# A change to a kernel

A Trainium2 kernel in Tile for eight cores. Each change is traced through the code before it is run; then its result is given, and at the end why.

## The inputs

From the reference program:

~~~python
kernel_name = 'mk_conv_attn_hybrid_d2_conv_nchw512_r2_44bffa'
~~~

The reference program's inputs, by name, type and shape, before any split over the cores:

~~~text
x: bfloat16 [4, 256, 32, 32]
L0_conv_wq: bfloat16 [32, 256]
L0_conv_wk: bfloat16 [32, 256]
L0_conv_wv: bfloat16 [256, 256]
L0_conv_gamma: bfloat16 [1]
L1_attn_gn_scale: bfloat16 [256]
L1_attn_gn_bias: bfloat16 [256]
L1_attn_w_qkv: bfloat16 [256, 768]
L1_attn_b_qkv: bfloat16 [768]
L1_attn_w_proj: bfloat16 [256, 256]
L1_attn_b_proj: bfloat16 [256]
L1_ffn_Wr: bfloat16 [256, 8]
L1_ffn_br: bfloat16 [8]
L1_ffn_W1: bfloat16 [8, 256, 1024]
L1_ffn_b1: bfloat16 [8, 1024]
L1_ffn_W2: bfloat16 [8, 1024, 256]
L1_ffn_b2: bfloat16 [8, 256]
~~~

## The kernel

This version passes the check below.

~~~python
import numpy as np
from contextlib import ExitStack
from concourse import mybir, bass
from concourse.libnrt import PhysicalAddress, get_dma_mask_from_physical, logical_to_physical_core_id
from concourse.kernels.custom_comms.operand import DstId, remote_transfer
F32 = mybir.dt.float32
BF = mybir.dt.bfloat16
I32 = mybir.dt.int32
I16 = mybir.dt.int16
A = mybir.ActivationFunctionType
ALU = mybir.AluOpType
AX = mybir.AxisListType
PSUM = bass.MemoryType.PSUM
ET = mybir.EngineType
NG = 2
TG = 256
CAP = 64
NS = 8 * CAP
SAFE = 80.0
def input_shard_spec():
    return {"x": (("core_a", "core_b"), None, None, None)}
def bc(ap, axis, n):
    u = ap.unsqueeze(axis)
    shp = list(u.shape)
    shp[axis] = n
    return u.to_broadcast(shp)
def phys_of(arm, logical):
    return logical_to_physical_core_id(logical, arm.node_id_4, trn_type="TRN2")
def send(arm, dst_phys, remote_sem, src, dst, one=False):
    pa = PhysicalAddress.from_phys(dst_phys)
    mask = get_dma_mask_from_physical(arm.pa.phys, dst_phys)
    return remote_transfer(
        dst_ids=[DstId(rid=pa.rid, pnc=pa.pnc)],
        dma_engine_mask=mask & -mask if one else mask,
        remote_sem=remote_sem.sem, src=src, dst=dst)
def n_engines(src_phys, dst_phys):
    return bin(get_dma_mask_from_physical(src_phys, dst_phys)).count("1")
def kernel(tc, ins, outs):
    nc = tc.nc
    ins = {k: v[tuple(slice(None) for _ in v.shape)] for k, v in ins.items()}
    pid = nc.sync.partition_id()
    half = pid % 2
    GROUP = [list(range(8))]
    with ExitStack() as es:
        cp = es.enter_context(tc.tile_pool(name="const", bufs=1))
        wk = es.enter_context(tc.tile_pool(name="work", bufs=2))
        pp = es.enter_context(tc.tile_pool(name="pbuf", bufs=4))
        l0cm = tc.tile_pool(name="l0", bufs=1)
        lp = l0cm.__enter__()
        psS = es.enter_context(tc.tile_pool(name="psS", bufs=2, space=PSUM))
        psA = es.enter_context(tc.tile_pool(name="psA", bufs=2, space=PSUM))
        psG = es.enter_context(tc.tile_pool(name="psG", bufs=2, space=PSUM))
        es.enter_context(tc.manual_schedule(engines={ET.PE, ET.Activation, ET.DVE, ET.SP}))
        def S():
            return psS.tile([128, 2, 512], F32, name="S", tag="S")
        def ACC():
            return psA.tile([128, 512], F32, name="acc", tag="acc")
        def GEN(shape, dt=F32):
            return psG.tile(shape, dt, name="gen", tag="gen")
        cols = [0.0]
        def mm(out, lhsT, rhs, **kw):
            n = 1
            for d in rhs.shape[1:]:
                n *= d
            cols[0] += n * rhs.shape[0] / 128
            nc.tensor.matmul(out, lhsT, rhs, **kw)
        nc.scalar.preload_act_table_set("natural_log_exp_and_others")
        wqk_sb = cp.tile([64, 256], BF, name="wqk_sb")
        nc.scalar.dma_start(out=wqk_sb[0:32], in_=ins["L0_conv_wq"])
        nc.scalar.dma_start(out=wqk_sb[32:64], in_=ins["L0_conv_wk"])
        x_sb = lp.tile([128, 2, 1024], BF, name="x_sb")
        xs = ins["x"][0].rearrange("(t p) h w -> p t (h w)", p=128)
        nc.sync.dma_start(out=x_sb[:, :, 0:512], in_=xs[:, :, bass.ds(half * 512, 512)])
        nc.sync.dma_start(out=x_sb[:, :, 512:1024], in_=xs[:, :, bass.ds(512 - half * 512, 512)])
        wv_sb = cp.tile([128, 2, 256], BF, name="wv_sb")
        nc.sync.dma_start(out=wv_sb[:], in_=ins["L0_conv_wv"].rearrange("(t p) c -> p t c", p=128))
        gam = cp.tile([128, 1], BF, name="gam")
        nc.scalar.dma_start(out=gam[:], in_=ins["L0_conv_gamma"].unsqueeze(0).to_broadcast([128, 1]))
        wqkv_sb = lp.tile([128, 2, 768], BF, name="wqkv_sb")
        nc.sync.dma_start(out=wqkv_sb[:], in_=ins["L1_attn_w_qkv"].rearrange("(t p) c -> p t c", p=128))
        gns = cp.tile([128, 2], BF, name="gns")
        gnb = cp.tile([128, 2], BF, name="gnb")
        nc.sync.dma_start(out=gns[:], in_=ins["L1_attn_gn_scale"].rearrange("(t p) -> p t", p=128))
        nc.sync.dma_start(out=gnb[:], in_=ins["L1_attn_gn_bias"].rearrange("(t p) -> p t", p=128))
        bq_sb = cp.tile([1, 768], BF, name="bq_sb")
        nc.sync.dma_start(out=bq_sb[:], in_=ins["L1_attn_b_qkv"].unsqueeze(0))
        wp_sb = cp.tile([128, 2, 256], BF, name="wp_sb")
        nc.sync.dma_start(out=wp_sb[:], in_=ins["L1_attn_w_proj"].rearrange("(t p) c -> p t c", p=128))
        bp_sb = cp.tile([1, 256], BF, name="bp_sb")
        nc.sync.dma_start(out=bp_sb[:], in_=ins["L1_attn_b_proj"].unsqueeze(0))
        br_sb = cp.tile([1, 8], BF, name="br_sb")
        nc.sync.dma_start(out=br_sb[:], in_=ins["L1_ffn_br"].unsqueeze(0))
        wr_sb = cp.tile([128, 2, 8], BF, name="wr_sb")
        nc.sync.dma_start(out=wr_sb[:], in_=ins["L1_ffn_Wr"].rearrange("(t p) c -> p t c", p=128))
        b1_sb = cp.tile([8, 1024], BF, name="b1_sb")
        nc.sync.dma_start(out=b1_sb[:], in_=ins["L1_ffn_b1"])
        b2bc = cp.tile([128, 4, 256], BF, name="b2bc")
        for r in range(2):
            nc.sync.dma_start(out=b2bc[64 * r:64 * r + 64], in_=ins["L1_ffn_b2"].rearrange("(p r) c -> r p c", r=2)[r].unsqueeze(0).to_broadcast([64, 4, 256]))
        W1 = [cp.tile([128, 2, 1024], BF, name=f"w1_{e}") for e in range(8)]
        W2 = [cp.tile([128, 8, 256], BF, name=f"w2_{e}") for e in range(8)]
        def load_w1(e):
            nc.sync.dma_start(out=W1[e][:], in_=ins["L1_ffn_W1"][e].rearrange("(t p) h -> p t h", p=128))
        def load_w2(e):
            nc.sync.dma_start(out=W2[e][:], in_=ins["L1_ffn_W2"][e].rearrange("(t p) c -> p t c", p=128))
        NEARLY = 5
        for e in range(NEARLY):
            load_w1(e)
        jmp = cp.tile([128, 128], F32, name="jmp")
        nc.gpsimd.iota(jmp[:], pattern=[[1, 128]], base=0, channel_multiplier=-1, allow_small_or_imprecise_dtypes=True)
        warm = cp.tile([128, 512], BF, name="warm")
        nc.vector.memset(warm[:], 0.0)
        onesb = cp.tile([128, 128], BF, name="onesb")
        nc.vector.memset(onesb[:], 1.0)
        quart = cp.tile([128, 1], BF, name="quart")
        nc.vector.memset(quart[:], 0.125)
        eps5 = cp.tile([128, 1], F32, name="eps5")
        nc.vector.memset(eps5[:], 1e-5)
        identb = cp.tile([128, 128], BF, name="identb")
        nc.vector.tensor_scalar(identb[:], jmp[:], 0.0, None, op0=ALU.is_equal)
        identf = cp.tile([128, 128], F32, name="identf")
        nc.vector.tensor_scalar(identf[:], jmp[:], 0.0, None, op0=ALU.is_equal)
        v0 = lp.tile([128, 8, 257], BF, name="v0")
        nc.gpsimd.memset(v0[:, :, 256:257], 1.0)
        mhalf = cp.tile([128, 2], F32, name="mhalf")
        nc.gpsimd.memset(mhalf[:], -0.5)
        jg = cp.tile([128, 16, 8], I32, name="jg")
        nc.gpsimd.iota(jg[:], pattern=[[8, 16], [0, 8]], base=0, channel_multiplier=-1)
        jgf = cp.tile([128, 128], F32, name="jgf")
        nc.gpsimd.tensor_copy(jgf[:], jg[:].rearrange("p a b -> p (a b)"))
        U = cp.tile([128, 128], BF, name="U")
        nc.gpsimd.tensor_scalar(U[:], jmp[:], 0.0, None, op0=ALU.is_gt)
        v1 = cp.tile([128, 8, 8, 33], BF, name="v1")
        nc.gpsimd.memset(v1[:, :, :, 32:33], 1.0)
        g1 = cp.tile([128, 128], F32, name="g1")
        nc.gpsimd.tensor_scalar(g1[:], jgf[:], 0.0, 1.0 / 8192, op0=ALU.is_le, op1=ALU.mult)
        g2 = cp.tile([128, 128], F32, name="g2")
        nc.gpsimd.tensor_scalar(g2[:], jgf[:], -8.0, None, op0=ALU.is_gt)
        Gm = cp.tile([128, 128], F32, name="Gm")
        nc.gpsimd.tensor_tensor(Gm[:], g1[:], g2[:], op=ALU.mult)
        hm2 = cp.tile([128, 2], F32, name="hm2")
        nc.gpsimd.memset(hm2[:], 0.0)
        for q4 in range(4):
            nc.gpsimd.memset(hm2[32 * q4:32 * q4 + 32, q4 % 2:q4 % 2 + 1], 1.0)
        gnsf = cp.tile([128, 2], F32, name="gnsf")
        nc.gpsimd.tensor_copy(gnsf[:], gns[:])
        wru = lp.tile([128, 2, 3, 256], BF, name="wru")
        for k in range(2):
            nc.gpsimd.tensor_copy(wru[:, k].rearrange("p t (h d) -> p t h d", h=8), wqkv_sb[:, k].rearrange("p (h t d) -> p t h d", h=8, t=3))
        bq3 = cp.tile([1, 3, 256], BF, name="bq3")
        nc.gpsimd.tensor_copy(bq3[:].rearrange("p t (h d) -> p t h d", h=8), bq_sb[:].rearrange("p (h t d) -> p t h d", h=8, t=3))
        iot = cp.tile([128, NS], I16, name="iot")
        nc.gpsimd.iota(iot[:], pattern=[[1, NS]], base=1, channel_multiplier=0)
        eid = cp.tile([128, 8], F32, name="eid")
        nc.gpsimd.iota(eid[:], pattern=[[1, 8]], base=0, channel_multiplier=0, allow_small_or_imprecise_dtypes=True)
        off2 = cp.tile([128, 2, 8], F32, name="off2")
        nc.gpsimd.iota(off2[:], pattern=[[0, 2], [CAP, 8]], base=1, channel_multiplier=0, allow_small_or_imprecise_dtypes=True)
        pw = S()
        def dummy(n, i=0, w=512):
            for _ in range(n):
                mm(pw[:, i, 0:w], warm[:, 0:128], warm[:, 0:w], start=True, stop=True, skip_group_check=True)
        dummy(5)
        pt = GEN([128, 2, 64], BF)
        for k in range(2):
            nc.tensor.transpose(pt[:, k], wqk_sb[:, k * 128:(k + 1) * 128], identb[0:64, 0:64])
        wqT = cp.tile([128, 2, 4, 32], BF, name="wqT")
        wkT = cp.tile([128, 2, 4, 32], BF, name="wkT")
        nc.vector.tensor_copy(wkT[:], bc(pt[:, :, 32:64], 2, 4))
        nc.vector.tensor_copy(wqT[:], bc(pt[:, :, 0:32], 2, 4))
        dummy(2)
        qT0 = lp.tile([128, 1024], BF, name="qT0")
        kT0 = lp.tile([128, 512], BF, name="kT0")
        gk0 = ACC()
        for k in range(2):
            mm(gk0[:], wkT[:, k].rearrange("p a b -> p (a b)"), x_sb[:, k, 0:512], start=(k == 0), stop=(k == 1))
        gq0 = ACC()
        for k in range(2):
            mm(gq0[:], wqT[:, k].rearrange("p a b -> p (a b)"), x_sb[:, k, 0:512], start=(k == 0), stop=(k == 1))
        nc.scalar.copy(kT0[:], gk0[:])
        for h in range(2):
            nc.vector.tensor_copy(qT0[:, h * 256:(h + 1) * 256], gq0[:, h * 256:(h + 1) * 256])
        pt2 = GEN([128, 2, 256], BF)
        for k in range(2):
            for o in range(2):
                nc.tensor.transpose(pt2[:, k, o * 128:(o + 1) * 128], wv_sb[:, o, k * 128:(k + 1) * 128], identb[:])
        wvT = cp.tile([128, 2, 256], BF, name="wvT")
        nc.scalar.copy(wvT[:], pt2[:])
        gq1 = GEN([128, 512])
        for k in range(2):
            mm(gq1[:], wqT[:, k].rearrange("p a b -> p (a b)"), x_sb[:, k, 512:1024], start=(k == 0), stop=(k == 1))
        gamf = cp.tile([128, 1], F32, name="gamf")
        nc.vector.tensor_copy(gamf[:], gam[:])
        nc.vector.tensor_copy(qT0[:, 512:1024], gq1[:])
        def l0_scores(ip):
            s = S()
            for r in range(2):
                ib = 2 * ip + r
                rg = 32 * (ib % 4)
                mm(s[:, r], qT0[rg:rg + 32, ib * 128:(ib + 1) * 128], kT0[rg:rg + 32, :], start=True, stop=True)
            return s
        def l0_v(ip):
            g = GEN([128, 2, 256])
            for r in range(2):
                ib = 2 * ip + r
                for k in range(2):
                    mm(g[:, r], x_sb[:, k, ib * 128:(ib + 1) * 128], wvT[:, k], start=(k == 0), stop=(k == 1))
            nc.vector.tensor_scalar(v0[:, 2 * ip:2 * ip + 2, 0:256], g[:], gamf[:], None, op0=ALU.mult)
        P0 = [pp.tile([128, 2, 512], BF, name="P", tag="P") for _ in range(4)]
        os_ = [ACC(), ACC()]
        def l0_exp(ip, s):
            nc.scalar.activation(P0[ip][:], s[:], A.Exp)
        def l0_pv(jb, ip):
            for r in range(2):
                ib = 2 * ip + r
                mm(os_[jb][:, 0:257], P0[ip][:, r, jb * 128:(jb + 1) * 128], v0[:, ib], start=(ib == 0), stop=(ib == 7))
        s0 = l0_scores(0)
        l0_exp(0, s0)
        l0_v(0)
        s1 = l0_scores(1)
        l0_exp(1, s1)
        l0_v(1)
        s2 = l0_scores(2)
        l0_exp(2, s2)
        l0_pv(0, 0)
        l0_pv(1, 0)
        l0_v(2)
        s3 = l0_scores(3)
        l0_exp(3, s3)
        l0_pv(0, 1)
        l0_pv(1, 1)
        l0_v(3)
        l0_pv(0, 2)
        l0_pv(1, 2)
        xT = lp.tile([128, 4, 256], BF, name="xT")
        g = GEN([128, 4, 256], BF)
        for r in range(4):
            for k in range(2):
                nc.tensor.transpose(g[:, r, k * 128:(k + 1) * 128], x_sb[:, k, r * 128:(r + 1) * 128], identb[:])
        nc.scalar.copy(xT[:], g[:])
        l0_pv(0, 3)
        l0_pv(1, 3)
        os_ += [GEN([128, 512]), GEN([128, 512])]
        for jb in (2, 3):
            for ip in range(4):
                l0_pv(jb, ip)
        t0 = lp.tile([128, 4, 256], F32, name="t0")
        t1b = lp.tile([128, 4, 256], BF, name="t1b")
        sqt = lp.tile([128, 4, 256], BF, name="sqt")
        base = cp.tile([128, 4, 256], F32, name="base")
        junk = lp.tile([128, 256], BF, name="junk")
        sm, ss, den, deni, mean, msq, var, rl, rs, nm2, r1 = ([lp.tile([128, 2], F32, name=f"{n}{i}") for i in range(2)] for n in (
            "sm", "ss", "den", "deni", "mean", "msq", "var", "rl", "rs", "nm2", "r1"))
        def den_of(jb):
            i, c = jb // 2, slice(jb % 2, jb % 2 + 1)
            nc.vector.tensor_scalar(den[i][:, c], os_[jb][:, 256:257], 1e-30, None, op0=ALU.max)
        def rec_of(jb):
            i, c = jb // 2, slice(jb % 2, jb % 2 + 1)
            nc.vector.reciprocal(deni[i][:, c], den[i][:, c])
        def t0_of(jb):
            i, c = jb // 2, slice(jb % 2, jb % 2 + 1)
            nc.vector.scalar_tensor_tensor(t0[:, jb], os_[jb][:, 0:256], deni[i][:, c], xT[:, jb], op0=ALU.mult, op1=ALU.add, accum_out=sm[i][:, c])
        def sq_of(jb):
            i, c = jb // 2, slice(jb % 2, jb % 2 + 1)
            nc.scalar.activation(junk[:], t0[:, jb], A.Square, accum_out=ss[i][:, c])
        def mean_of(i):
            nc.vector.tensor_scalar(mean[i][:], sm[i][:], 1.0 / 256, None, op0=ALU.mult)
        def msq_of(i):
            nc.vector.tensor_tensor(msq[i][:], mean[i][:], mean[i][:], op=ALU.mult)
        def var_of(i):
            nc.vector.scalar_tensor_tensor(var[i][:], ss[i][:], 1.0 / 256, msq[i][:], op0=ALU.mult, op1=ALU.subtract)
        def rs_of(i):
            nc.scalar.activation(rl[i][:], var[i][:], A.Ln, bias=eps5[:])
            nc.scalar.activation(rs[i][:], rl[i][:], A.Exp, scale=-0.5)
        def t1_of(jb):
            i, c = jb // 2, slice(jb % 2, jb % 2 + 1)
            nc.vector.tensor_scalar(t1b[:, jb], t0[:, jb], mean[i][:, c], rs[i][:, c], op0=ALU.subtract, op1=ALU.mult)
        def sqt_of(jb):
            nc.vector.tensor_tensor(sqt[:, jb], t1b[:, jb], t1b[:, jb], op=ALU.mult)
        pw = S()
        cst = S()
        pm = cst[:, 0, 0:16]
        pb = cst[:, 0, 16:22]
        pwr = cst[:, 0, 32:48].rearrange("p (k e) -> p k e", k=2)
        for k in range(2):
            mm(pm[:, 0:8], onesb[:], wr_sb[:, k], start=(k == 0), stop=(k == 1), skip_group_check=True)
        mm(pm[:, 8:16], onesb[0:1, :], br_sb[:], start=True, stop=True, skip_group_check=True)
        dummy(2)
        for g in range(2):
            for t in range(3):
                c = 3 * g + t
                for k in range(2):
                    mm(pb[:, c:c + 1], wru[:, k, t, g * 128:(g + 1) * 128], gnb[:, k:k + 1], start=(k == 0), stop=False, skip_group_check=True)
                mm(pb[:, c:c + 1], bq3[0:1, t, g * 128:(g + 1) * 128], onesb[0:1, 0:1], start=False, stop=True, skip_group_check=True)
        dummy(3)
        den_of(0)
        den_of(1)
        rec_of(0)
        rec_of(1)
        t0_of(0)
        sq_of(0)
        t0_of(1)
        sq_of(1)
        den_of(2)
        mean_of(0)
        rec_of(2)
        msq_of(0)
        t0_of(2)
        sq_of(2)
        var_of(0)
        rs_of(0)
        den_of(3)
        rec_of(3)
        t0_of(3)
        sq_of(3)
        t1_of(0)
        mean_of(1)
        t1_of(1)
        msq_of(1)
        var_of(1)
        rs_of(1)
        sqt_of(0)
        sqt_of(1)
        t1_of(2)
        t1_of(3)
        nc.scalar.activation(sqt[:, 2], t1b[:, 2], A.Square)
        sqt_of(3)
        hTo = cp.tile([128, 1024], BF, name="hTo")
        hTp = cp.tile([128, 1024], BF, name="hTp")
        sto = cp.tile([128, 4], F32, name="sto")
        stp = cp.tile([128, 4], F32, name="stp")
        pst = ACC()
        gT_ = [GEN([128, 512], BF), GEN([128, 512], BF)]
        def stat_mm(i, src, jb, first):
            for k in range(2):
                c = 2 * k + i
                mm(pst[:, c:c + 1], src[:, jb, k * 128:(k + 1) * 128], onesb[:, 0:1], start=(first and k == 0), stop=(jb == 3), skip_group_check=True)
        for jb in range(4):
            for k in range(2):
                nc.tensor.transpose(gT_[k][:, jb * 128:(jb + 1) * 128], t1b[:, jb, k * 128:(k + 1) * 128], identb[:])
            stat_mm(0, t1b, jb, jb == 0)
            if jb == 1:
                dummy(2)
        for jb in range(4):
            stat_mm(1, sqt, jb, False)
        nc.vector.tensor_copy(sto[:], pst[:, 0:4])
        nc.scalar.copy(hTo[:, 0:512], gT_[0][:])
        nc.vector.tensor_copy(hTo[:, 512:1024], gT_[1][:])
        with tc.collective(replica_groups=GROUP, shared_outs=[hTp[:], stp[:]], sems=2) as cc:
            for arm in tc.SwitchCoreId([ET.Pool], n=512):
                peer = phys_of(arm, arm.logical ^ 1)
                cc.remote_dma_fused([send(arm, peer, cc.sems[0], sto[:], stp[:], one=True)])
                cc.remote_dma_fused([send(arm, peer, cc.sems[1], hTo[:], hTp[:])])
            cc.wait_inc(cc.sems[0], 1, acquire=[stp[:]])
            cc.wait_inc(cc.sems[1], 16, acquire=[hTp[:]])
        gate = cp.tile([128, 4], F32, name="gate")
        nc.sync.dma_start(out=gate[:], in_=stp[:])
        dummy(2)
        pbc = GEN([128, 256])
        gw = GEN([128, 2, 256], BF)
        for k in range(2):
            for c in range(2):
                nc.tensor.transpose(gw[:, c, k * 128:(k + 1) * 128], wp_sb[:, k, c * 128:(c + 1) * 128], identb[:])
        dummy(4)
        bqk = cp.tile([128, 6], F32, name="bqk")
        nc.vector.tensor_copy(bqk[:], pb)
        cm = cp.tile([128, 8], F32, name="cm")
        nc.vector.tensor_scalar(cm[:], pm[:, 0:8], 1.0 / 256, None, op0=ALU.mult)
        brb = cp.tile([128, 8], F32, name="brb")
        nc.vector.tensor_copy(brb[:], pm[:, 8:16])
        wpT = lp.tile([128, 2, 256], BF, name="wpT")
        nc.scalar.copy(wpT[:], gw[:])
        wrf = cp.tile([128, 2, 8], F32, name="wrf")
        nc.vector.tensor_copy(wrf[:], wr_sb[:])
        wrc = cp.tile([128, 2, 8], F32, name="wrc")
        nc.vector.tensor_tensor(wrc[:], wrf[:], bc(cm[:], 1, 2), op=ALU.subtract)
        vbc = cp.tile([128, 2], BF, name="vbc")
        nc.vector.tensor_copy(vbc[:], bqk[:].rearrange("p (g t) -> p g t", t=3)[:, :, 2])
        wr2 = cp.tile([128, 2, 2, 8], BF, name="wr2")
        nc.vector.tensor_copy(wr2[:, 0], wrc[:])
        nc.vector.tensor_tensor(wr2[:, 1], wrc[:], wr2[:, 0], op=ALU.subtract)
        mm(pbc[:], onesb[0:1, :], bp_sb[:], start=True, stop=False)
        for k in range(2):
            mm(pbc[:], vbc[:, k:k + 1].to_broadcast([128, 128]), wp_sb[:, k], start=False, stop=(k == 1))
        prow = cp.tile([128, 256], F32, name="prow")
        nc.scalar.copy(prow[:], pbc[:])
        wr3 = cp.tile([128, 2, 3, 256], BF, name="wr3")
        nc.vector.tensor_scalar(wr3[:, 0], wru[:, 0], gnsf[:, 0:1], None, op0=ALU.mult)
        nc.scalar.activation(wr3[:, 1], wru[:, 1], A.Copy, scale=gnsf[:, 1:2])
        bqm = cp.tile([128, 1], F32, name="bqm")
        nc.vector.tensor_tensor(bqm[:], bqk[:, 0:1], hm2[:, 1:2], op=ALU.mult)
        for i in range(2):
            nc.vector.tensor_scalar(r1[i][:], rs[i][:], 1.0, None, op0=ALU.add)
            nc.vector.scalar_tensor_tensor(nm2[i][:], mean[i][:], -1.0, rs[i][:], op0=ALU.mult, op1=ALU.mult)
        gg = ACC()
        ggv = gg[:, 0:4].rearrange("p (k i) -> p k i", k=2)
        mm(gg[:, 0:4], Gm[:], sto[:], start=True, stop=False)
        mm(gg[:, 0:4], Gm[:], stp[:], start=False, stop=True)
        gmu = cp.tile([128, 2, 2], F32, name="gmu")
        nc.vector.tensor_copy(gmu[:], ggv)
        gb_ = cp.tile([128, 2], F32, name="gb_")
        nc.vector.scalar_tensor_tensor(gb_[:], gmu[:, :, 0], -1.0, gmu[:, :, 0], op0=ALU.mult, op1=ALU.mult)
        gvar = cp.tile([128, 2], F32, name="gvar")
        nc.vector.tensor_tensor(gvar[:], gb_[:], gmu[:, :, 1], op=ALU.add)
        gl_ = cp.tile([128, 2], F32, name="gl_")
        nc.scalar.activation(gl_[:], gvar[:], A.Ln, bias=eps5[:])
        grs = cp.tile([128, 2], F32, name="grs")
        nc.scalar.activation(grs[:], gl_[:], A.Exp, scale=-0.5)
        for k in range(2):
            for c in range(2):
                for i in range(2):
                    mm(pwr[:, k], wpT[:, c, k * 128:(k + 1) * 128], wr2[:, i, c], start=(c == 0 and i == 0), stop=(c == 1 and i == 1), skip_group_check=True)
        dummy(6)
        hn = [cp.tile([128, 2, 512], BF, name=f"hn{i}") for i in range(2)]
        wpr = cp.tile([128, 2, 2, 8], BF, name="wpr")
        def norm_h(i, lo, n):
            for k in range(2):
                nc.vector.tensor_scalar(hn[i][:, k, lo:lo + n], (hTo, hTp)[i][:, k * 512 + lo:k * 512 + lo + n], gmu[:, k, 0:1], grs[:, k:k + 1], op0=ALU.subtract, op1=ALU.mult)
        norm_h(0, 0, 256)
        norm_h(0, 256, 256)
        base2 = cp.tile([128, 2, 4, 256], BF, name="base2")
        for jb in range(4):
            i, c = jb // 2, slice(jb % 2, jb % 2 + 1)
            nc.gpsimd.tensor_scalar(base[:, jb], t0[:, jb], r1[i][:, c], nm2[i][:, c], op0=ALU.mult, op1=ALU.add)
        for jb in range(4):
            nc.gpsimd.tensor_tensor(base[:, jb], base[:, jb], prow[:], op=ALU.add)
            nc.gpsimd.tensor_copy(base2[:, 0, jb], base[:, jb])
            nc.gpsimd.tensor_tensor(base2[:, 1, jb], base[:, jb], base2[:, 0, jb], op=ALU.subtract)
        qm = [cp.tile([128, 2, 512], BF, name=f"qm{g}") for g in range(2)]
        kT = [cp.tile([128, 1024], BF, name=f"kT{g}") for g in range(2)]
        def q_mm(g, lo, n, tile):
            for k in range(2):
                mm(tile[:, 0:n], wr3[:, k, 0, g * 128:(g + 1) * 128], hn[0][:, k, lo:lo + n], start=(k == 0), stop=(k == 1))
        def k_mm(g, ch, tile):
            for k in range(2):
                mm(tile[:], wr3[:, k, 1, g * 128:(g + 1) * 128], hn[ch][:, k], start=(k == 0), stop=(k == 1))
        def make_k(g, ch):
            gk = GEN([128, 512])
            k_mm(g, ch, gk)
            nc.vector.tensor_scalar(kT[g][:, ch * 512:(ch + 1) * 512], gk[:], bqk[:, 3 * g + 1:3 * g + 2], None, op0=ALU.add)
        def make_v(ip):
            g = GEN([128, 2, 256])
            for r in range(2):
                b = 2 * ip + r
                for k in range(2):
                    mm(g[:, r], hn[b // 4][:, k, (b % 4) * 128:(b % 4 + 1) * 128], wr3[:, k, 2], start=(k == 0), stop=(k == 1))
            nc.vector.tensor_copy(v1[:, 2 * ip:2 * ip + 2, :, 0:32], g[:].rearrange("p a (h d) -> p a h d", h=8))
        gk_ = GEN([128, 512])
        gq_ = ACC()
        q_mm(0, 0, TG, gq_)
        for lo in (0, 256):
            for k in range(2):
                mm(gk_[:, lo:lo + 256], wr3[:, k, 1, 0:128], hn[0][:, k, lo:lo + 256], start=(k == 0), stop=(k == 1), skip_group_check=True)
        nc.vector.tensor_scalar(qm[0][:, 0, 0:TG], gq_[:, 0:TG], bqk[:, 0:1], hm2[:, 0:1], op0=ALU.add, op1=ALU.mult)
        nc.scalar.activation(qm[0][:, 1, 0:TG], gq_[:, 0:TG], A.Identity, bias=bqm[:], scale=hm2[:, 1:2])
        nc.scalar.activation(kT[0][:, 0:256], gk_[:, 0:256], A.Identity, bias=bqk[:, 1:2])
        nc.vector.tensor_scalar(kT[0][:, 256:512], gk_[:, 256:512], bqk[:, 1:2], None, op0=ALU.add)
        nc.vector.tensor_copy(wpr[:, 0], pwr)
        norm_h(1, 0, 512)
        nc.vector.tensor_tensor(wpr[:, 1], pwr, wpr[:, 0], op=ALU.subtract)
        dummy(2)
        for e in range(8):
            if e >= NEARLY:
                load_w1(e)
            load_w2(e)
        SCALE = float(1.0 / np.sqrt(32.0))
        baseT = cp.tile([128, 2, 2, 512], BF, name="baseT")
        lb = cp.tile([128, 4, 8], F32, name="lb")
        b1T = cp.tile([128, 8, 8], BF, name="b1T")
        def prep():
            make_v(0)
            make_k(0, 1)
            yield
            gq = GEN([128, 512])
            q_mm(1, 0, 512, gq)
            qt = wk.tile([128, 512], BF, name="qt")
            nc.vector.tensor_scalar(qt[:], gq[:], bqk[:, 3:4], None, op0=ALU.add)
            for a in range(2):
                nc.vector.tensor_scalar(qm[1][:, a], qt[:], hm2[:, a:a + 1], None, op0=ALU.mult)
            yield
            make_v(1)
            yield
            make_k(1, 0)
            yield
            make_v(2)
            yield
            make_k(1, 1)
            yield
            make_v(3)
            yield
            gq = GEN([128, 512])
            q_mm(0, TG, TG, gq)
            for a in range(2):
                nc.vector.tensor_scalar(qm[0][:, a, TG:2 * TG], gq[:, 0:TG], bqk[:, 0:1], hm2[:, a:a + 1], op0=ALU.add, op1=ALU.mult)
            yield
            for i in range(2):
                for c in range(2):
                    gt = GEN([128, 512], BF)
                    for nb in range(4):
                        nc.tensor.transpose(gt[:, nb * 128:(nb + 1) * 128], base2[:, i, nb, c * 128:(c + 1) * 128], identb[:])
                    if i == 0:
                        nc.vector.tensor_scalar(baseT[:, i, c], gt[:], 0.0, None, op0=ALU.add)
                    else:
                        nc.vector.tensor_copy(baseT[:, i, c], gt[:])
                    yield
            pl = GEN([128, 4, 8])
            for nb in range(4):
                first = True
                for (i, j) in ((0, 0), (0, 1), (1, 0)):
                    for c in range(2):
                        mm(pl[:, nb], baseT[:, i, c, nb * 128:(nb + 1) * 128], wr2[:, j, c], start=first, stop=(i == 1 and c == 1), skip_group_check=True)
                        first = False
                if nb % 2:
                    if nb == 3:
                        nc.vector.tensor_copy(lb[:], pl[:])
                    yield
            gb = GEN([128, 8, 8], BF)
            for hb in range(8):
                nc.tensor.transpose(gb[:, hb], b1_sb[:, hb * 128:(hb + 1) * 128], identb[0:8, 0:8])
            nc.vector.tensor_copy(b1T[:], gb[:])
            yield
        G = [dict(t=t) for t in range(NG)]
        for t in range(NG):
            G[t]["att"] = cp.tile([128, 2, 256], BF, name=f"att{t}")
            G[t]["attT"] = cp.tile([128, 2, 256], BF, name=f"attT{t}")
            G[t]["t2"] = cp.tile([128, 2, 256], F32, name=f"t2_{t}")
            G[t]["t2T"] = cp.tile([128, 2, 256], F32, name=f"t2T_{t}")
            G[t]["DT"] = cp.tile([128, 4, 256], BF, name=f"DT{t}")
            G[t]["ob"] = cp.tile([128, 2, 256], BF, name=f"ob{t}")
        l0cm.__exit__(None, None, None)
        lp2 = es.enter_context(tc.tile_pool(name="late", bufs=1, reuse_waits="tile"))
        hpool = es.enter_context(tc.tile_pool(name="hpool", bufs=5, reuse_waits="tile"))
        hpre, gT = {}, {}
        every = lp2.tile([128, 7, 2, 2, 256], BF, name="every")
        def norm_group(t, g, ov):
            att = G[t]["att"]
            rc = wk.tile([128, 2, 4], F32, name="arc")
            nc.vector.reciprocal(rc[:], ov[:, :, :, 32])
            for nb in range(2):
                nc.vector.tensor_tensor(att[:, nb, g * 128:(g + 1) * 128].rearrange("p (h d) -> p h d", h=4), ov[:, nb, :, 0:32], bc(rc[:, nb], 2, 32), op=ALU.mult)
        def att_T(t, k):
            ga = GEN([128, 256], BF)
            for nb in range(2):
                nc.tensor.transpose(ga[:, nb * 128:(nb + 1) * 128], G[t]["att"][:, nb, k * 128:(k + 1) * 128], identb[:])
            nc.vector.tensor_copy(G[t]["attT"][:, k], ga[:])
        def front(t):
            d = G[t]
            attT, t2, t2T = d["attT"], d["t2"], d["t2T"]
            att_T(t, 1)
            yield
            gp = GEN([128, 2, 256])
            gl = GEN([128, 2, 8])
            for nb in range(2):
                for k in range(2):
                    mm(gp[:, nb], attT[:, k, nb * 128:(nb + 1) * 128], wp_sb[:, k], start=(k == 0), stop=(k == 1), skip_group_check=True)
            for nb in range(2):
                for k in range(2):
                    for i in range(2):
                        mm(gl[:, nb], attT[:, k, nb * 128:(nb + 1) * 128], wpr[:, i, k], start=(k == 0 and i == 0), stop=(k == 1 and i == 1), skip_group_check=True)
            mv = wk.tile([128, 2, 2], F32, name="fmv")
            rs = wk.tile([128, 2], F32, name="frs")
            bs = wk.tile([128, 2, 6], F32, name="fbs")
            for nb in range(2):
                nc.vector.tensor_tensor(t2[:, nb], gp[:, nb], base[:, 2 * t + nb], op=ALU.add)
            for nb in range(2):
                nc.vector.bn_stats(bs[:, nb], t2[:, nb])
            for nb in range(2):
                nc.vector.bn_aggr(mv[:, nb], bs[:, nb])
            la = wk.tile([128, 2, 8], F32, name="la")
            nc.vector.tensor_tensor(la[:], gl[:], lb[:, 2 * t:2 * t + 2], op=ALU.add)
            ve = wk.tile([128, 2], F32, name="ve")
            nc.vector.tensor_scalar(ve[:], mv[:, :, 1], 1e-5, None, op0=ALU.add)
            nc.gpsimd.tensor_tensor(rs[:], ve[:], mhalf[:], op=ALU.pow)
            xt = wk.tile([128, 2, 256], BF, name="xt")
            for nb in range(2):
                nc.gpsimd.tensor_scalar(xt[:, nb], t2[:, nb], mv[:, nb, 0:1], rs[:, nb:nb + 1], op0=ALU.subtract, op1=ALU.mult)
            yield
            gpT = GEN([128, 2, 256])
            for c in range(2):
                for k in range(2):
                    mm(gpT[:, c], wp_sb[:, k, c * 128:(c + 1) * 128], attT[:, k], start=(k == 0), stop=(k == 1), skip_group_check=True)
            nc.vector.tensor_tensor(t2T[:], gpT[:], baseT[:, 0, :, t * TG:(t + 1) * TG], op=ALU.add)
            nc.gpsimd.tensor_tensor(t2T[:], t2T[:], baseT[:, 1, :, t * TG:(t + 1) * TG], op=ALU.add)
            yield
            lg = wk.tile([128, 2, 8], F32, name="lg")
            for nb in range(2):
                nc.vector.scalar_tensor_tensor(lg[:, nb], la[:, nb], rs[:, nb:nb + 1], brb[:], op0=ALU.mult, op1=ALU.add)
            m8 = wk.tile([128, 2, 8], F32, name="m8")
            i8 = wk.tile([128, 2, 8], mybir.dt.uint32, name="i8")
            oh = wk.tile([128, 2, 8], BF, name="oh")
            for nb in range(2):
                nc.vector.max(m8[:, nb], lg[:, nb])
            for nb in range(2):
                nc.vector.max_index(i8[:, nb], m8[:, nb], lg[:, nb])
            nc.vector.tensor_tensor(oh[:], bc(eid[:], 1, 2), i8[:, :, 0:1].to_broadcast([128, 2, 8]), op=ALU.is_equal)
            yield
            gx = GEN([128, 2, 2, 8])
            mm(gx[:, :, 0], U[:], bc(oh[:, 0], 1, 2), start=True, stop=True, skip_group_check=True)
            mm(gx[:, :, 1], onesb[:], bc(oh[:, 0], 1, 2), start=True, stop=False, skip_group_check=True)
            mm(gx[:, :, 1], U[:], bc(oh[:, 1], 1, 2), start=False, stop=True, skip_group_check=True)
            ohk = wk.tile([128, 2, 8], F32, name="ohk")
            nc.vector.scalar_tensor_tensor(ohk[:], gx[:, 0], float(CAP), oh[:], op0=ALU.is_lt, op1=ALU.mult)
            gx3 = wk.tile([128, 2, 8], F32, name="gx3")
            slot = wk.tile([128, 2], F32, name="slot")
            gxo = wk.tile([128, 2, 8], F32, name="gxo")
            nc.vector.tensor_tensor(gxo[:], gx[:, 1], off2[:], op=ALU.add)
            nc.vector.tensor_tensor(gx3[:], gxo[:], ohk[:], op=ALU.mult)
            nc.vector.tensor_reduce(slot[:], gx3[:], axis=AX.X, op=ALU.add)
            D = wk.tile([128, 2, NS], BF, name="D")
            for nb in range(2):
                nc.vector.tensor_scalar(D[:, nb], iot[:], slot[:, nb:nb + 1], None, op0=ALU.is_equal)
            yield
            xg = wk.tile([128, 2, NS], BF, name="xg")
            gs = [GEN([128, NS]), GEN([128, NS])]
            for k in range(2):
                for nb in range(2):
                    mm(gs[k][:], xt[:, nb, k * 128:(k + 1) * 128], D[:, nb], start=(nb == 0), stop=(nb == 1))
            nc.vector.tensor_copy(xg[:, 0], gs[0][:])
            if t == 1:
                nc.scalar.copy(xg[:, 1], gs[1][:])
            else:
                nc.vector.tensor_copy(xg[:, 1], gs[1][:])
            d["xg"] = xg
            d["D"] = D
            yield
        def make_DT(t, eng):
            d = G[t]
            gd = GEN([128, 4, 256], BF)
            for sb in range(4):
                for nb in range(2):
                    nc.tensor.transpose(gd[:, sb, nb * 128:(nb + 1) * 128], d["D"][:, nb, sb * 128:(sb + 1) * 128], identb[:])
            if eng is nc.scalar:
                nc.scalar.copy(d["DT"][:], gd[:])
            else:
                nc.vector.tensor_copy(d["DT"][:], gd[:])
        def w1_mm(t, e, g):
            for hb in range(8):
                for k in range(2):
                    mm(g[:, hb], W1[e][:, k, hb * 128:(hb + 1) * 128], G[t]["xg"][:, k, e * CAP:(e + 1) * CAP], start=(k == 0), stop=(k == 1), skip_group_check=True)
        def w1_one(t, e):
            g = GEN([128, 8, CAP])
            w1_mm(t, e, g)
            if e % 2 == 0:
                hpre[t, e // 2] = hpool.tile([128, 2, 8, CAP], BF, name="hpre", tag="hpre")
            nc.vector.tensor_tensor(hpre[t, e // 2][:, e % 2], g[:], bc(b1T[:, :, e], 2, CAP), op=ALU.add)
        def w1_all(t):
            for e in range(8):
                w1_one(t, e)
                w1_done.append(e)
                yield
        def gelu_pair(t, p):
            gT[t, p] = hpool.tile([128, 2, 8, CAP], BF, name="gT", tag="gT")
            nc.scalar.activation(gT[t, p][:], hpre[t, p][:], A.Gelu)
        def w2_pair(t, p, gy, first):
            for hb in range(8):
                for r in range(2):
                    e = 2 * p + r
                    mm(gy[64 * r:64 * r + 64, :], gT[t, p][:, r, hb], W2[e][:, hb], start=(hb == 0 and first), stop=(hb == 7), skip_group_check=True)
        def y_pair(t, p, Y, gz):
            for c in range(2):
                mm(gz[:, c], Y[:, c * 128:(c + 1) * 128], G[t]["DT"][:, p], start=(p == 0 and c == 0), stop=(p == 3), skip_group_check=True)
        def finish_group(t, gz):
            d = G[t]
            for c in range(2):
                nc.vector.tensor_tensor(d["ob"][:, c], gz[:, c], d["t2T"][:, c], op=ALU.add)
        steps = [(t, g, m) for t in range(NG) for g in range(2) for m in range(8)]
        def scores(i, n=0):
            t, g, m = steps[i]
            s = S()
            w = min(512, int(n - cols[0] - 512))
            if w >= 64:
                mm(s[:, 1, 0:w], warm[:, 0:128], warm[:, 0:w], start=True, stop=True, skip_group_check=True)
            cols[0] = 0.0
            for b in range(2):
                mm(s[:, b].rearrange("p (a n) -> p a n", a=2), kT[g][64 * b:64 * b + 64, m * 128:(m + 1) * 128], qm[g][64 * b:64 * b + 64, :, t * TG:(t + 1) * TG], start=True, stop=True, skip_group_check=True)
            return s
        pend = [scores(0), scores(1)]
        fill = []
        w1_done = []
        def run_fill(n=1):
            for _ in range(n):
                while fill:
                    try:
                        next(fill[0])
                        break
                    except StopIteration:
                        fill.pop(0)
        def spaced(gen, gaps):
            for n in gaps:
                next(gen, None)
                for _ in range(n):
                    yield
            yield from gen
        def late_norm(t, g, o):
            def gen():
                norm_group(t, g, o)
                yield
                if g == 0:
                    att_T(t, 0)
                    yield
            return gen()
        fill.append(prep())
        def pv(i, P):
            t, g, m = steps[i]
            if m == 0:
                acc = ACC()
                ovs[t, g] = acc[:, 0:264].rearrange("p (n h d) -> p n h d", n=2, h=4)
            for h in range(4):
                for nb in range(2):
                    mm(ovs[t, g][:, nb, h], P[:, h, nb * 128:(nb + 1) * 128], v1[:, m, 4 * g + h], start=(m == 0 and h == 0 and nb == 0), stop=(m == 7 and h == 3 and nb == 1), skip_group_check=True)
        ovs = {}
        prev = None
        for i, (t, g, m) in enumerate(steps):
            P = pp.tile([128, 4, TG], BF, name="P", tag="P")
            nc.scalar.activation(P[:].rearrange("p a b -> p (a b)"), pend[i][:].rearrange("p a b -> p (a b)"), A.Exp, scale=SCALE)
            if i:
                pv(i - 1, prev)
                if m == 0:
                    tl, gl_ = steps[i - 1][0:2]
                    fill.insert(0, late_norm(tl, gl_, ovs[tl, gl_]))
                    if (tl, gl_) == (0, 1):
                        fill += [spaced(front(0), (1, 1, 3, 1, 2)), w1_all(0)]
            run_fill(2 if i in (9, 17, 24) else 1)
            if i + 2 < len(steps):
                pend.append(scores(i + 2, 950))
            prev = P
        pv(len(steps) - 1, prev)
        Ys = [[lp2.tile([128, 256], BF, name=f"Y{t}{p}") for p in range(4)] for t in range(NG)]
        def w2_Y(t, p):
            gy = ACC()
            w2_pair(t, p, gy[:, 0:256], True)
            nc.vector.tensor_tensor(Ys[t][p][:], gy[:, 0:256], b2bc[:, p], op=ALU.add)
        def w1_pair(t, p):
            d = G[t]
            s = S()
            sv = s[:].rearrange("p r (a b) -> p r a b", a=8)
            for r in range(2):
                w1_mm(t, 2 * p + r, sv[:, r])
            hpre[t, p] = hpool.tile([128, 2, 8, CAP], BF, name="hpre", tag="hpre")
            nc.vector.tensor_tensor(hpre[t, p][:], sv, bc(b1T[:, :, 2 * p:2 * p + 2].rearrange("p h e -> p e h"), 3, CAP), op=ALU.add)
            gelu_pair(t, p)
        norm_group(1, 1, ovs[1, 1])
        if len(w1_done) % 2:
            w1_one(0, len(w1_done))
            w1_done.append(len(w1_done))
        w2q = []
        for p in range(len(w1_done) // 2):
            gelu_pair(0, p)
            w2q.append(p)
        left = list(range(len(w1_done) // 2, 4))
        def more_w1(n):
            for _ in range(n):
                if left:
                    p = left.pop(0)
                    w1_pair(0, p)
                    w2q.append(p)
        pendY = []
        def more_w2(n):
            for _ in range(n):
                if w2q:
                    p = w2q.pop(0)
                    gy = ACC()
                    w2_pair(0, p, gy[:, 0:256], True)
                    pendY.append((p, gy))
        def more_Y():
            while pendY:
                p, gy = pendY.pop(0)
                nc.vector.tensor_tensor(Ys[0][p][:], gy[:, 0:256], b2bc[:, p], op=ALU.add)
        f1 = front(1)
        next(f1)
        next(f1)
        more_w1(1)
        more_w2(1)
        next(f1)
        more_w1(4)
        more_w2(1)
        next(f1)
        next(f1)
        more_Y()
        more_w2(1)
        next(f1)
        more_Y()
        make_DT(0, nc.scalar)
        w1_pair(1, 0)
        w1_pair(1, 1)
        more_w2(4)
        more_Y()
        make_DT(1, nc.scalar)
        gz0 = GEN([128, 2, 256])
        for p in range(4):
            y_pair(0, p, Ys[0][p], gz0)
        w1_pair(1, 2)
        w2_Y(1, 0)
        w1_pair(1, 3)
        finish_group(0, gz0)
        w2_Y(1, 1)
        gz1 = GEN([128, 2, 256])
        y_pair(1, 0, Ys[1][0], gz1)
        w2_Y(1, 2)
        y_pair(1, 1, Ys[1][1], gz1)
        w2_Y(1, 3)
        y_pair(1, 2, Ys[1][2], gz1)
        y_pair(1, 3, Ys[1][3], gz1)
        finish_group(1, gz1)
        ovw = outs[0].rearrange("b (k p) h w -> p b k (h w)", p=128)
        with tc.collective(replica_groups=GROUP, shared_outs=[every[:]], sems=14, stream="out") as cc:
            for t in range(NG):
                ob = G[t]["ob"]
                for arm in tc.SwitchCoreId([ET.Pool, ET.SP], n=512):
                    rank = arm.logical % 8
                    root = phys_of(arm, arm.logical - rank)
                    if rank:
                        cc.remote_dma_fused([send(arm, root, cc.sems[7 * t + rank - 1], ob[:], every[:, rank - 1, t])])
                    else:
                        if t == 0:
                            cc.wait_entry_barrier(synchronizes=[every[:]])
                        nc.sync.dma_start(out=ovw[:, 0, :, t * TG:(t + 1) * TG], in_=ob[:])
                        for r in (1, 2, 4, 5, 6, 3, 7):
                            cc.wait_inc(cc.sems[7 * t + r - 1], n_engines(phys_of(arm, arm.logical + r), root), acquire=[every[:, r - 1, t]])
                            lo = (r % 2) * 512 + t * TG
                            nc.sync.dma_start(out=ovw[:, r // 2, :, lo:lo + TG], in_=every[:, r - 1, t])
~~~

## The check

Each version is built for the chip and then run in the instruction-level simulator with its race detector on. The run must end, and the outputs must be finite and agree with the reference within bounds. A version can fail by a data race, a semaphore race, a deadlock, NaN or inf, wrong values, a read of memory that it has not written, or a refusal by the build. The simulator fills memory that was never written with NaN and refuses most reads of bytes that still belong to an earlier tile. Tile gives a tile its slot at its first write; tiles of one tag take their slots in the order in which the code first writes them, while other ready work may be reordered; a deadlock over slots is found when the kernel is built.

## Change 1, to the kernel above

~~~diff
--- before.py
+++ after.py
@@ -16,7 +16,7 @@
 TG = 256
 CAP = 64
 NS = 8 * CAP
-SAFE = 80.0
+DEN_LO, DEN_HI = 1e-20, 1e34
 def input_shard_spec():
     return {"x": (("core_a", "core_b"), None, None, None)}
 def bc(ap, axis, n):
@@ -112,8 +112,6 @@
         nc.vector.memset(warm[:], 0.0)
         onesb = cp.tile([128, 128], BF, name="onesb")
         nc.vector.memset(onesb[:], 1.0)
-        quart = cp.tile([128, 1], BF, name="quart")
-        nc.vector.memset(quart[:], 0.125)
         eps5 = cp.tile([128, 1], F32, name="eps5")
         nc.vector.memset(eps5[:], 1e-5)
         identb = cp.tile([128, 128], BF, name="identb")
@@ -124,6 +122,8 @@
         nc.gpsimd.memset(v0[:, :, 256:257], 1.0)
         mhalf = cp.tile([128, 2], F32, name="mhalf")
         nc.gpsimd.memset(mhalf[:], -0.5)
+        mone = cp.tile([128, 1], F32, name="mone")
+        nc.gpsimd.memset(mone[:], -1.0)
         jg = cp.tile([128, 16, 8], I32, name="jg")
         nc.gpsimd.iota(jg[:], pattern=[[8, 16], [0, 8]], base=0, channel_multiplier=-1)
         jgf = cp.tile([128, 128], F32, name="jgf")
@@ -292,6 +292,17 @@
                     mm(pb[:, c:c + 1], wru[:, k, t, g * 128:(g + 1) * 128], gnb[:, k:k + 1], start=(k == 0), stop=False, skip_group_check=True)
                 mm(pb[:, c:c + 1], bq3[0:1, t, g * 128:(g + 1) * 128], onesb[0:1, 0:1], start=False, stop=True, skip_group_check=True)
         dummy(3)
+        bad0 = lp.tile([128, 4], BF, name="bad0")
+        for i in range(2):
+            hi = lp.tile([128, 2], F32, name=f"bhi{i}")
+            lo = lp.tile([128, 2], F32, name=f"blo{i}")
+            nc.gpsimd.tensor_scalar(hi[:], den[i][:], DEN_HI, None, op0=ALU.is_gt)
+            nc.gpsimd.tensor_scalar(lo[:], den[i][:], DEN_LO, None, op0=ALU.is_lt)
+            nc.gpsimd.tensor_tensor(bad0[:, 2 * i:2 * i + 2], hi[:], lo[:], op=ALU.add)
+        pf0 = ACC()
+        for c in range(4):
+            mm(pf0[0:1, 0:1], bad0[:, c:c + 1], onesb[:, 0:1], start=(c == 0), stop=(c == 3))
+        flag0 = lp.tile([1, 1], I32, name="flag0")
         den_of(0)
         den_of(1)
         rec_of(0)
@@ -320,6 +331,8 @@
         rs_of(1)
         sqt_of(0)
         sqt_of(1)
+        nc.scalar.copy(flag0[:], pf0[0:1, 0:1])
+        unsafe0 = nc.values_load(flag0[0:1, 0:1], engines=(ET.PE, ET.Activation, ET.Pool), min_val=0, max_val=512)
         t1_of(2)
         t1_of(3)
         nc.scalar.activation(sqt[:, 2], t1b[:, 2], A.Square)
@@ -345,6 +358,74 @@
         nc.vector.tensor_copy(sto[:], pst[:, 0:4])
         nc.scalar.copy(hTo[:, 0:512], gT_[0][:])
         nc.vector.tensor_copy(hTo[:, 512:1024], gT_[1][:])
+        def slow_l0():
+            with tc.tile_pool(name="slow0", bufs=1) as sp:
+                sT = sp.tile([128, 1024], F32, name="sT")
+                pe = sp.tile([128, 1024], BF, name="pe")
+                pn = sp.tile([128, 1024], BF, name="pn")
+                pT = sp.tile([128, 8, 128], BF, name="pT")
+                av = sp.tile([128, 256], F32, name="av")
+                mx = sp.tile([128, 512], F32, name="mx")
+                df = sp.tile([128, 512], F32, name="df")
+                nmx = sp.tile([128, 1], F32, name="nmx")
+                ds = sp.tile([128, 1], F32, name="ds")
+                rds = sp.tile([128, 1], F32, name="rds")
+                for jb in range(4):
+                    i, c = jb // 2, slice(jb % 2, jb % 2 + 1)
+                    for hh in range(2):
+                        g = GEN([128, 512])
+                        mm(g[:], kT0[0:32, jb * 128:(jb + 1) * 128], qT0[0:32, hh * 512:(hh + 1) * 512], start=True, stop=True)
+                        nc.scalar.copy(sT[:, hh * 512:(hh + 1) * 512], g[:])
+                    n = 512
+                    a, b = sT[:, 0:n], sT[:, n:2 * n]
+                    while n:
+                        nc.gpsimd.tensor_tensor(df[:, 0:n], a, b, op=ALU.subtract)
+                        nc.gpsimd.tensor_scalar(df[:, 0:n], df[:, 0:n], 0.0, None, op0=ALU.is_gt)
+                        nc.gpsimd.tensor_tensor(mx[:, 0:n], a, df[:, 0:n], op=ALU.mult)
+                        nc.gpsimd.tensor_scalar(df[:, 0:n], df[:, 0:n], -1.0, 1.0, op0=ALU.mult, op1=ALU.add)
+                        nc.gpsimd.tensor_tensor(df[:, 0:n], b, df[:, 0:n], op=ALU.mult)
+                        nc.gpsimd.tensor_tensor(mx[:, 0:n], mx[:, 0:n], df[:, 0:n], op=ALU.add)
+                        n //= 2
+                        a, b = mx[:, 0:n], mx[:, n:2 * n]
+                    nc.gpsimd.tensor_scalar(nmx[:], mx[:, 0:1], -1.0, None, op0=ALU.mult)
+                    nc.scalar.activation(pe[:], sT[:], A.Exp, bias=nmx[:], accum_out=ds[:])
+                    nc.gpsimd.tensor_tensor(rds[:], ds[:], mone[:], op=ALU.pow)
+                    nc.scalar.activation(pn[:], pe[:], A.Copy, scale=rds[:])
+                    for hh in range(2):
+                        g = GEN([128, 4, 128], BF)
+                        for q in range(4):
+                            nc.tensor.transpose(g[:, q], pn[:, (4 * hh + q) * 128:(4 * hh + q + 1) * 128], identb[:])
+                        nc.scalar.copy(pT[:, 4 * hh:4 * hh + 4], g[:])
+                    g = GEN([128, 256])
+                    for ib in range(8):
+                        mm(g[:], pT[:, ib], v0[:, ib, 0:256], start=(ib == 0), stop=(ib == 7))
+                    nc.scalar.copy(av[:], g[:])
+                    nc.gpsimd.tensor_tensor(t0[:, jb], av[:], xT[:, jb], op=ALU.add)
+                    nc.scalar.activation(junk[:], t0[:, jb], A.Copy, accum_out=sm[i][:, c])
+                    nc.scalar.activation(junk[:], t0[:, jb], A.Square, accum_out=ss[i][:, c])
+                for i in range(2):
+                    nc.gpsimd.tensor_scalar(mean[i][:], sm[i][:], 1.0 / 256, None, op0=ALU.mult)
+                    nc.gpsimd.tensor_tensor(msq[i][:], mean[i][:], mean[i][:], op=ALU.mult)
+                    nc.gpsimd.tensor_scalar(var[i][:], ss[i][:], 1.0 / 256, 1e-5, op0=ALU.mult, op1=ALU.add)
+                    nc.gpsimd.tensor_tensor(var[i][:], var[i][:], msq[i][:], op=ALU.subtract)
+                    nc.gpsimd.tensor_tensor(rs[i][:], var[i][:], mhalf[:], op=ALU.pow)
+                for jb in range(4):
+                    i, c = jb // 2, slice(jb % 2, jb % 2 + 1)
+                    nc.gpsimd.tensor_scalar(t1b[:, jb], t0[:, jb], mean[i][:, c], rs[i][:, c], op0=ALU.subtract, op1=ALU.mult)
+                    nc.gpsimd.tensor_tensor(sqt[:, jb], t1b[:, jb], t1b[:, jb], op=ALU.mult)
+                g = GEN([128, 4])
+                for (j, src) in ((0, t1b), (1, sqt)):
+                    for k in range(2):
+                        for jb in range(4):
+                            mm(g[:, 2 * k + j:2 * k + j + 1], src[:, jb, k * 128:(k + 1) * 128], onesb[:, 0:1], start=(j == 0 and k == 0 and jb == 0), stop=(jb == 3), skip_group_check=True)
+                nc.scalar.copy(sto[:], g[:])
+                for k in range(2):
+                    g = GEN([128, 512], BF)
+                    for jb in range(4):
+                        nc.tensor.transpose(g[:, jb * 128:(jb + 1) * 128], t1b[:, jb, k * 128:(k + 1) * 128], identb[:])
+                    nc.scalar.copy(hTo[:, k * 512:(k + 1) * 512], g[:])
+        with tc.If(unsafe0 > 0):
+            slow_l0()
         with tc.collective(replica_groups=GROUP, shared_outs=[hTp[:], stp[:]], sems=2) as cc:
             for arm in tc.SwitchCoreId([ET.Pool], n=512):
                 peer = phys_of(arm, arm.logical ^ 1)
~~~

### Trace

**Step 1. The hunks in order.**
- `SAFE` becomes `DEN_LO, DEN_HI = 1e-20, 1e34`.
- The tile `quart` and its memset go. No printed line reads `quart` or `SAFE`.
- `mone`, `[128,1]` F32 in `const`, is added with a Pool memset of -1.0.
- After `dummy(3)`: `bad0`, `bhi0/1`, `blo0/1` in `l0`; three Pool ops per `i` that read `den[i]`; `pf0 = ACC()` (tag `acc`, two slots) with four matmuls; `flag0` `[1,1]` I32.
- After `sqt_of(1)`: a ScalarE copy of `pf0[0:1, 0:1]` to `flag0`, and `values_load` on PE, Activation and Pool.
- After the `hTo` copies: `slow_l0`, with pool `slow0` and GEN tiles, under `tc.If(unsafe0 > 0)`.

**Step 2. Constants.** `mone` is written by `nc.gpsimd.memset(mone[:], -1.0)` in the prologue and read only in `slow_l0` as the exponent of `rds`. Both operands are `[128,1]`. 1e-20 and 1e34 are normal fp32 values. This hunk is clean.

**Step 3. Who writes `den[i]` before the new Pool reads?** The tiles come from the tuple `sm, ss, den, deni, ...`, built by `lp.tile([128, 2], F32, ...)`, which only names them. The sole writer is `den_of`:
`nc.vector.tensor_scalar(den[i][:, c], os_[jb][:, 256:257], 1e-30, None, op0=ALU.max)`.
The calls in code order are `den_of(0)`, `den_of(1)`, later `den_of(2)`, later `den_of(3)`. The definition `def den_of(jb)` stands above the new block, but a definition issues nothing.

By hand, the new block sits between `dummy(3)` and `den_of(0)`:
- i=0: `tensor_scalar(hi[:], den[0][:], DEN_HI, ...)` reads columns 0 and 1 of `den0`. Writes traced so far: none.
- Again for i=0: `tensor_scalar(lo[:], den[0][:], DEN_LO, ...)`. Still none.
- i=1: the same two reads of `den1`. Its writers, `den_of(2)` and `den_of(3)`, come still later.

**Step 4. Could the scheduler move the reads behind the writers?** Pool is not in `manual_schedule(engines={ET.PE, ET.Activation, ET.DVE, ET.SP})`, so its ready work may be reordered. Dependencies follow access history in trace order, however. A read traced before a write of the same bytes makes the later write a write-after-read: `den_of(0)` must follow `hi` and `lo`, not the reverse. No edge in the other direction exists, so reordering cannot supply the data. On every legal schedule the read comes first.

**Step 5. Does `den` hold anything at that time?** A tile gets its slot at its first write, and `den0` has had none, so the read addresses a tile with no data of its own. If an address is assigned anyway, the bytes lie in the `l0` region, which no printed line has filled under that name, so they are the simulator's NaN or another tile's leftovers. `l0` is opened once with `bufs=1`, and no earlier round writes `den`. The failure is a read of memory never written. A comparison might turn NaN into 0 and hide it from the flag, but the read itself is what the check refuses.

**Step 6. `pf0 = ACC()`: does the slot order lock up?** `psA` has two slots, held by `os_[0]` and `os_[1]`. The first write of `pf0` is the matmul with c=0, waiting on the release of `os_[0]`, whose last reader is `t0_of(0)` on VectorE, traced after it. Chain: `den_of(0)`, `rec_of(0)`, `t0_of(0)` on VectorE; these need `os_[0]`, `xT` and the Pool reads of `den0`, and nothing from `pf0`. PE stands at the `pf0` matmul while VectorE proceeds, so no cycle arises from those lines. `pst = ACC()` then takes the slot of `os_[1]`, released by `t0_of(1)`. Closed, leaving aside how the builder treats the unwritten `den`.

**Step 7. The `pf0` matmuls.** `bad0[:, c:c+1]` is `[128,1]` BF, `onesb[:, 0:1]` is `[128,1]`, and the output is `[1,1]`. `start` at c=0 and `stop` at c=3 form one chain. The sum is a count of at most 512, within `max_val=512`. ScalarE reads PSUM and writes I32 to SBUF, then `values_load` reads `flag0`. Legal.

**Step 8. `slow_l0`.** Pool touches only SBUF, `sT`, `mx`, `df`, `av`, `xT` and `t0` among others. PSUM is evacuated by `nc.scalar.copy`, which respects the Trainium skill's PSUM page, where GpSimd has no PSUM port. The max loop: n=512 compares `sT` halves; then n=256 compares `mx[:, 0:256]` with `mx[:, 256:512]`; the last trip n=1 leaves `mx[:, 0:1]`, then n=0 ends it. In each trip after the first, `mx[:, 0:n]` overwrites `a` only after `df` was taken from it, elementwise in place, and `b` lies above it. Sound. The two GEN slots held by `gT_` are released by the `hTo` copies before the block. `hTo` and `sto` are rewritten before the collective's sends.

**Step 9. Space.** Growth is about 15 KiB, so the peak is added up. `const` 141024 bytes, `work` 2 × 6848 = 13696, `pbuf` 8192, `l0` 30112 including the new 32-byte tiles, `slow0` 4096 + 3 × 2048 + 1024 + 2 × 2048 + 96 = 15456. The total is 208480 against the skill's SBUF page figure of about 208 KiB usable (212992 bytes). It fits, by some 4.4 KiB.

**Step 10. Weighing.** The guard block reads `den0` and `den1` ahead of all four `den_of` calls, and trace order forbids the reverse. That fault is certain on every schedule and comes well before the `If`. The builder may instead reject a tile read without a slot, which the printed lines do not show; a build refusal is the second possibility and a slot deadlock a third. The forecast is a read of memory never written.

Verdict before the run: it reads memory that it has not written, or goes out of bounds (chance of passing: 4 in 100).

### Result

The version read memory that it had not written, or went out of bounds.

~~~text
concourse.bass_interp.WorkerFailure: Worker process crashed during simulation: 1 (exit code 1), 2 (exit code 1), 3 (exit code 1), 4 (exit code 1), 5 (exit code 1), 6 (exit code 1), 7 (exit code 1), 8 (exit code 1)
Worker 1 raised RuntimeError: Attempt to read data for sbuf tensor den0_362 (id: 79) accessed memory that's uninitialized
(The other workers' errors are in this exception's `raised`, and on stderr.)
~~~

## Trying a fix

Step 3 found it: the message's `den0_362` is `den[0]`, whose first reader is `nc.gpsimd.tensor_scalar(hi[:], den[i][:], DEN_HI, ...)`, ahead of `den_of(0)`. Both `den` tiles share the slip, so the whole guard block moves behind `den_of(3)`, just before the `flag0` copy.

~~~diff
--- before.py
+++ after.py
@@ -293,15 +293,4 @@
                 mm(pb[:, c:c + 1], bq3[0:1, t, g * 128:(g + 1) * 128], onesb[0:1, 0:1], start=False, stop=True, skip_group_check=True)
         dummy(3)
-        bad0 = lp.tile([128, 4], BF, name="bad0")
-        for i in range(2):
-            hi = lp.tile([128, 2], F32, name=f"bhi{i}")
-            lo = lp.tile([128, 2], F32, name=f"blo{i}")
-            nc.gpsimd.tensor_scalar(hi[:], den[i][:], DEN_HI, None, op0=ALU.is_gt)
-            nc.gpsimd.tensor_scalar(lo[:], den[i][:], DEN_LO, None, op0=ALU.is_lt)
-            nc.gpsimd.tensor_tensor(bad0[:, 2 * i:2 * i + 2], hi[:], lo[:], op=ALU.add)
-        pf0 = ACC()
-        for c in range(4):
-            mm(pf0[0:1, 0:1], bad0[:, c:c + 1], onesb[:, 0:1], start=(c == 0), stop=(c == 3))
-        flag0 = lp.tile([1, 1], I32, name="flag0")
         den_of(0)
         den_of(1)
@@ -332,4 +321,15 @@
         sqt_of(0)
         sqt_of(1)
+        bad0 = lp.tile([128, 4], BF, name="bad0")
+        for i in range(2):
+            hi = lp.tile([128, 2], F32, name=f"bhi{i}")
+            lo = lp.tile([128, 2], F32, name=f"blo{i}")
+            nc.gpsimd.tensor_scalar(hi[:], den[i][:], DEN_HI, None, op0=ALU.is_gt)
+            nc.gpsimd.tensor_scalar(lo[:], den[i][:], DEN_LO, None, op0=ALU.is_lt)
+            nc.gpsimd.tensor_tensor(bad0[:, 2 * i:2 * i + 2], hi[:], lo[:], op=ALU.add)
+        pf0 = ACC()
+        for c in range(4):
+            mm(pf0[0:1, 0:1], bad0[:, c:c + 1], onesb[:, 0:1], start=(c == 0), stop=(c == 3))
+        flag0 = lp.tile([1, 1], I32, name="flag0")
         nc.scalar.copy(flag0[:], pf0[0:1, 0:1])
         unsafe0 = nc.values_load(flag0[0:1, 0:1], engines=(ET.PE, ET.Activation, ET.Pool), min_val=0, max_val=512)
~~~

All four `den_of` calls now precede the Pool reads, so both columns of both tiles are written. `pf0` still comes before `pst` in tag `acc`, and the readers of `os_[0]` and `os_[1]` are already traced, so the slots close. No tile is added. The remaining risk is a fault hidden so far: the `values_load` and the `If` with its own pool and PSUM tiles have not run. A pass is likelier than not. Chance of passing: 77 in 100.

The patched version passed the check.

The run confirms that the guard's reads behind all four `den_of` calls pass the check; the patched version was not run on a chip. The patch cures the fault and keeps the whole change. The block could also stand right after `den_of(3)`. The result does not show whether the check's inputs entered `slow_l0`, so its arithmetic is not proven.

## Why change 1 failed

Most reads, the guard's Pool reads among them, need an earlier write of the same bytes, and Tile orders accesses by their trace history. A write traced after a read waits for that read and cannot feed it. The message shows the need for the write; the order comes from the code. Before the change the only readers of `den` were the `rec_of` calls, each traced after the `den_of` of its column.

The guard would be wrong on a chip too (not run): `bad0` would be computed from leftover bytes, so `unsafe0` would not reflect the real denominators, and `slow_l0` could be skipped when needed.

The trace in hindsight. Steps 3 and 4 decided it: the sole writer is `den_of`, and trace order turns its calls after the guard into write-after-read. Step 5's forecast of an uninitialized read held as well. Step 1 is wrong where it says that three Pool ops per `i` read `den[i]`: the two `tensor_scalar` ops read it, and the `tensor_tensor` reads only `hi` and `lo`.

Recounted: `const` 141024 bytes, two `work` buffers of 6848, `pbuf` 8192, `l0` 30112 and `slow0` 15456 give 208480, below about 208 KiB; at most 128 × 4 = 512 flags.

Step 10 left open a builder refusal or a slot deadlock. The workers reached simulation, so the build did neither. In the patched version `pf0` still takes its slot in `acc` when `os_[0]` is released, but the last reader of `os_[0]`, `t0_of(0)`, is now traced before it.

To carry over. When a guard is inserted beside helper definitions, find the calls, not the `def`, that write the bytes it reads, and check that every byte has such a write traced earlier (here both columns of each `den` tile); Tile turns a later write into a write-after-read and cannot supply the data.
